# A change to a kernel

A Trainium2 kernel in raw Bass. Each change is traced through the code before it is run; then its result is given, and at the end why.

## The inputs

From the reference program:

~~~python
kernel_name = 'mk_cond_seq_d2_seqx_r8_97dd11'
~~~

The reference program's inputs, by name, type and shape:

~~~text
x: float32 [16, 128, 144]
cond_1152: float32 [16, 144]
L0_cond_W_qkv: float32 [144, 432]
L0_cond_b_qkv: float32 [432]
L0_cond_W_proj: float32 [144, 144]
L0_cond_b_proj: float32 [144]
L0_cond_W_fc1: float32 [144, 576]
L0_cond_b_fc1: float32 [576]
L0_cond_W_fc2: float32 [576, 144]
L0_cond_b_fc2: float32 [144]
L0_cond_W_ada: float32 [144, 864]
L0_cond_b_ada: float32 [864]
L1_cond_P: float32 [144, 64]
L1_cond_W: float32 [2016, 144]
L1_cond_b: float32 [2016]
~~~

## The kernel

This version passes the check below. Parts that the changes do not touch are left out, as marked.

~~~python
from contextlib import ExitStack
from math import factorial
import concourse.bass as bass
from concourse import mybir
ALU = mybir.AluOpType
ACT = mybir.ActivationFunctionType
AX = mybir.AxisListType
F32 = mybir.dt.float32
BF16 = mybir.dt.bfloat16
I32 = mybir.dt.int32
class Links:
    def __init__(self, eng, sem, apart=None):
        self.eng, self.sem, self.base, self.n, self.apart = eng, sem, 0, 0, apart
    def link(self, ins):
        self.n += 1
        ins.then_inc(self.sem, 1)
        wait(self.eng, self.sem, self.base + self.n, self.apart)
    def mark(self, ins):
        self.n += 1
        ins.then_inc(self.sem, 1)
        return self.n
    def need(self, mark):
        wait(self.eng, self.sem, self.base + mark, self.apart)
    def paired(self, body, per, first, loop_first, loop_last, last):
        for b in range(first, loop_first):
            body(b, b % 2)
        with self.eng.Fori(loop_first // 2, (loop_last + 1) // 2) as i:
# ... lines 28 to 33 left out
        self.n += per * (loop_last - loop_first + 1)
        for b in range(loop_last + 1, last + 1):
            body(b, b % 2)
def wait(eng, sem, value, apart=None):
    if isinstance(value, int) and value <= 0:
        return
    eng.wait_ge(sem, value)
    if apart is not None and not isinstance(value, int):
        eng.sem_inc(apart, 1)
def adaln_block_then_rotation(nc, x, cond, W_qkv, b_qkv, W_proj, b_proj, W_fc1, b_fc1, W_fc2, b_fc2,
                              W_ada, b_ada, P, W, bvec, gates_dram, out):
    B, L, C = x.shape
    H = 16
    D = C // H
    FF = W_fc1.shape[1]
    RD = P.shape[1]
    NSK = W.shape[0]
    EPS = 1e-6
    SCALE = float(D) ** -0.5
    C1, C2 = 128, C - 128
    K2 = C2 + 1
    SL = 64
    NP6 = 6 * D
    NC = B // 2
    FK = FF // 128
    FR = FF - 128 * FK
    WP = 126
    WK = NSK // WP
    QB = RD // B
    N_ID, N_ALL, N_FILL = 8, 11, 21
    SQ = 4
    DEG = 12
    THETA = 1.58
    XSQ = 12
    assert B >= DEG + SQ and L == 128 and NSK == RD * (RD - 1) // 2 and WP * WK == NSK and B % 2 == 0
    with ExitStack() as ctx:
        def sb(name, shape, dt=F32):
            return ctx.enter_context(nc.sbuf_tensor(name, shape, dt))
        def sem(name):
            return ctx.enter_context(nc.semaphore(name))
        bank = [ctx.enter_context(nc.psum_tensor(f"bank{i}", [128, 512], F32)) for i in range(8)]
# ... lines 75 to 116 left out
        QT = [[sb(f"QT{p}{n}", [128, H // 4, 128], BF16) for n in range(2)] for p in range(2)]
        KT = [[sb(f"KT{p}{n}", [128, 2, H // 4, 128], BF16) for n in range(2)] for p in range(2)]
        v144 = sb("v144", [128, C])
        V = [sb(f"V{p}", [128, H, 32]) for p in range(2)]
        nmax = sb("nmax", [128, 2, 8])
        nmr = sb("nmr", [128, 2, 8])
        NM = sb("NM", [128, 2, SL], BF16)
        NMT = sb("NMT", [128, 128], BF16)
        E = sb("E", [128, 4, 4, 128])
        Osb = sb("Osb", [128, 512])
        rsum = sb("rsum", [128, 128])
        ON = sb("ON", [128, 4, 128])
# ... lines 129 to 134 left out
        UT = sb("UT", [128, C])
        U1, U2 = sb("U1", [C1, RD]), sb("U2", [C2, RD])
        ET = sb("ET", [RD, 2, RD])
        PT = sb("PT", [RD, C])
        Z = sb("Z", [128, 3 * RD])
# ... lines 140 to 173 left out
        (s_xn, s_xnT, s_hT, s_qkv, s_qk32, s_v144, s_V, s_hi, s_rest, s_mid, s_lo, s_QKp, s_QKT, s_S, s_max, s_nm,
         s_nmT, s_NMT, s_ST, s_E, s_pv, s_on, s_proj, s_x1, s_st1) = (
            sem(n) for n in ("s_xn", "s_xnT", "s_hT", "s_qkv", "s_qk32", "s_v144", "s_V", "s_hi", "s_rest", "s_mid", "s_lo",
                             "s_QKp", "s_QKT", "s_S", "s_max", "s_nm", "s_nmT", "s_NMT", "s_ST", "s_E", "s_pv",
                             "s_on", "s_proj", "s_x1", "s_st1"))
        s_zm, s_sel, s_Grow, s_Gstep, s_root, s_Brow, s_Bstep, s_O, s_sums, s_rsum, s_div, s_pr = (
            sem(n) for n in ("s_zm", "s_sel", "s_Grow", "s_Gstep", "s_root", "s_Brow", "s_Bstep", "s_O", "s_sums", "s_rsum", "s_div", "s_pr"))
        s_diag, s_dred, s_usc, s_ETp, s_ET, s_UTp, s_UT, s_Up, s_U, s_Mp, s_M = (
            sem(n) for n in ("s_diag", "s_dred", "s_usc", "s_ETp", "s_ET", "s_UTp", "s_UT", "s_Up", "s_U", "s_Mp", "s_M"))
# ... lines 183 to 185 left out
        def slot(h):
            g, p = h // 2, h % 2
            return g, p, 2 * (g // 4) + p, g % 4
        def head(q, i):
            return 2 * (4 * (q // 2) + i) + q % 2
        def within(b, first, last):
            return not isinstance(b, int) or first <= b <= last
        def normalizing(b):
            return within(b, -2, B - 3)
        def prepares(b):
            return within(b, -1, B - 2)
        def scoring(b):
            return within(b, 0, B - 1)
        def weighing(b):
            return within(b, 1, B)
        def closing(b):
            return within(b, 2, B + 1)
        ATTENTION = (-2, 2, DEG - 1, B + 1)
        MLP = (-1, 4, B - 3, B + 2)
        def only(b, step):
            return isinstance(b, int) and b == step
        def term(b):
            return within(b, 2, DEG)
        def squaring(b):
            return isinstance(b, int) and DEG + 2 <= b < DEG + 2 + SQ
        def parts_of(stack, first, n, step):
            slots = stack[:, :, 0:NP6].rearrange("p h (s d) -> p h s d", d=D)
            return slots[:, :, first:first + (n - 1) * step + 1:step, :]
        PLACES = (((0, 3, 1), (3, 2, 2), (4, 1, 1)), ((2, 3, 1), (0, 2, 5), (1, 1, 1)))
        def heads_of(t, which):
            return t[:, which, :].rearrange("p (h a d) -> p h a d", h=H, a=1)
# ... lines 217 to 247 left out
            def store(b):
                wait(sp, m_out, b + 1)
                sp.dma_start(out[bass.ds(b, 1), :, :].rearrange("a t c -> t (a c)"),
                             x_all[:, bass.ds(b, 1), :].rearrange("p a c -> p (a c)")).then_inc(s_out, 16)
# ... lines 252 to 256 left out
        def _(pool):
# ... lines 258 to 260 left out
            def make(ins, done):
                made[done] = made.get(done, 0) + 1
                ins.then_inc(done, 1)
                pool.wait_ge(done, made[done])
            def diagonal(t, own=slice(0, 128)):
                size = t.shape[1]
                make(nc.gpsimd.affine_select(out=t, in_=zeros[own, 0:size], compare_op=ALU.not_equal, fill=1.0,
                                             base=0, pattern=[[-1, size]], channel_multiplier=1), k_id)
            def below_diagonal(t, own, fill):
                make(nc.gpsimd.affine_select(out=t, in_=zeros[own, 0:RD], compare_op=ALU.is_ge, fill=fill,
                                             base=0, pattern=[[1, RD]], channel_multiplier=-1), k_id)
# ... lines 272 to 295 left out
            assert made[k_all] == N_ALL
            def inverse_roots(first, last, seen, n, done):
                wait(pool, seen, n, s_apart[0])
                var = mv[:, first:last, 1:2].rearrange("p b a -> p (b a)")
                link(nc.gpsimd.tensor_scalar(rstd[:, first:last], var, EPS, None, ALU.add))
                nc.gpsimd.tensor_tensor(rstd[:, first:last], rstd[:, first:last], mhalf[:, first:last],
                                        ALU.pow).then_inc(done, 1)
            inverse_roots(0, B, s_var1, 1, s_rstd1)
            def rest(b, which, stack):
                wait(pool, s_hi, 2 * b + 1 + which, s_apart[0])
                wait(pool, s_lo, 2 * b, s_apart[0])
                nc.gpsimd.tensor_tensor(heads_of(res, which), heads_of(qk32, which),
                                        parts_of(stack, PLACES[which][0][0], 1, 1), ALU.subtract).then_inc(s_rest, 1)
            def low(b, which, stack):
                wait(pool, s_mid, 2 * b + 1 + which, s_apart[0])
                nc.gpsimd.tensor_tensor(parts_of(stack, *PLACES[which][2]), heads_of(res, which),
                                        parts_of(stack, PLACES[which][1][0], 1, 1), ALU.subtract).then_inc(s_lo, 1)
            def selector(k, n):
                wait(pool, s_Brow, k - 3, s_apart[0])
                nc.gpsimd.tensor_copy(sel[:, n, :], ident[:, bass.ds(k, 1)].to_broadcast([128, 128])).then_inc(s_sel, 1)
            def square_root(k):
                wait(pool, s_Gstep, k + 1, s_apart[0])
                at = bass.ds(k, 1)
                link(nc.gpsimd.tensor_tensor(root[:, at], rec[:, at], mhalf[:, 0:1], ALU.pow))
                nc.gpsimd.tensor_tensor(nroot2[:, at], root[:, at], mtwo[:, :], ALU.mult).then_inc(s_root, 1)
            def masked_column(k):
                wait(pool, s_Bstep, k, s_apart[0])
                nc.gpsimd.tensor_tensor(zm[:, :], Z[:, bass.ds(k + 2 * RD, 1)], negmask[:, bass.ds(k, 1)],
                                        ALU.mult).then_inc(s_zm, 1)
            def coefficient(b):
                nc.gpsimd.tensor_tensor(ckI[:, :], ident[:, :], coef[:, bass.ds(b - 2, 1)].to_broadcast([128, 128]),
                                        ALU.mult).then_inc(s_ck, 1)
            def spread_values(b, parity):
                wait(pool, s_v144, b + 1, s_apart[0])
                wait(pool, s_pv, 4 * b - 4, s_apart[0])
                nc.gpsimd.tensor_copy(V[parity][:, :, 0:D], v144[:, :].rearrange("p (h d) -> p h d", h=H)).then_inc(s_V, 1)
            def added(b):
                wait(pool, s_pr, b + 2, s_apart[0])
                xb = x_all[:, bass.ds(b, 1), :].rearrange("p a c -> p (a c)")
                nc.gpsimd.tensor_tensor(xb, xb, tmp[:, :], ALU.add).then_inc(s_x1, 1)
            def scales_of_U():
                pool.wait_ge(s_Bstep, RD)
                nc.gpsimd.tensor_tensor(dG[:, :], Z[:, 0:RD], eye2[:, :], ALU.mult).then_inc(s_diag, 1)
                nc.gpsimd.tensor_tensor(dB[:, :], Z[:, 2 * RD:3 * RD], eye2[:, :], ALU.mult).then_inc(s_diag, 1)
                pool.wait_ge(s_dred, 2)
                link(nc.gpsimd.tensor_tensor(usc[:, 2:3], usc[:, 0:1], mhalf[:, 0:1], ALU.pow))
                link(nc.gpsimd.tensor_scalar(usc[:, 3:4], usc[:, 1:2], 0.0, -2.0, ALU.is_ge, ALU.mult))
                nc.gpsimd.tensor_scalar(usc[:, 0:1], usc[:, 3:4], 1.0, usc[:, 2:3], ALU.add, ALU.mult).then_inc(s_usc, 1)
            def attention(b, parity):
                for q in range(4):
                    if q == 1 and only(b, B):
                        scales_of_U()
                        inverse_roots(0, B - 2, s_var2, 1, s_rstd2)
                    if q == 3 and closing(b):
                        added(b - 2)
                    if scoring(b):
                        square_root(QB * b + q)
                        masked_column(QB * b + q)
                    if q == 0 and term(b):
                        coefficient(b)
                    if q == 0 and prepares(b):
                        rest(b + 1, 0, qs)
                        rest(b + 1, 1, ks)
                    if q == 1 and prepares(b):
                        low(b + 1, 0, qs)
                        low(b + 1, 1, ks)
                    if scoring(b) and not (isinstance(b, int) and b == B - 1 and q > 0):
                        selector(QB * b + q + 3, (q + 3) % 4)
                    if q == 0 and scoring(b):
                        spread_values(b, parity)
            for k in range(3):
                selector(k, k)
            lk.paired(attention, QB, *ATTENTION)
            inverse_roots(B - 2, B, s_var2, 2, s_rstd2)
        @block.scalar
        def _(act):
            lk = Links(act, o_act)
            link = lk.link
            act.dma_start(wada1[:, :], W_ada[0:C1, :]).then_inc(s_lda, 16)
            act.dma_start(wada2[0:C2, :], W_ada[C1:C, :]).then_inc(s_lda, 16)
            act.dma_start(wada2[C2:K2, :], b_ada.rearrange("(a n) -> a n", a=1)).then_inc(s_lda, 16)
            for p in range(2):
                act.dma_start(p1[:, p, :], P[0:C1, :]).then_inc(s_ldP, 16)
                act.dma_start(p2[:, p, :], P[C1:C, :]).then_inc(s_ldP, 16)
            act.dma_start(wqkv1[:, :], W_qkv[0:C1, :]).then_inc(s_ldq, 16)
            act.wait_ge(k_pad, 1)
            act.dma_start(wqkv2[0:C2, :], W_qkv[C1:C, :]).then_inc(s_ldq, 16)
            act.dma_start(wqkv2[C2:K2, :], b_qkv.rearrange("(a n) -> a n", a=1)).then_inc(s_ldq, 16)
            act.wait_ge(s_ldc, 16)
            nc.scalar.activation(sexp[:, :], cond_sb[:, :], ACT.Exp, scale=-1.0).then_inc(s_sil, 1)
            act.wait_ge(k_all, 6)
            nc.scalar.activation(headsel[:, :, :, :].rearrange("p a g t -> p (a g) t"),
                                 hs[:, :, :].rearrange("p a (g t) -> p (a g) t", t=1).to_broadcast([128, 16, 128]),
                                 ACT.Copy).then_inc(k_head, 1)
            for n in range(4):
                wait(act, s_wTp, n + 1)
                nc.scalar.activation(wskT1[:, 504 * n:504 * n + 504], bank[2 * (n % 2)][:, 0:504], ACT.Copy).then_inc(s_wTd1, 1)
            def evacuated(M, bk, seen, n, done):
                act.wait_ge(seen, n)
                nc.scalar.activation(M[:, :, :].rearrange("p c n -> p (c n)"), bank[bk][:, :], ACT.Copy).then_inc(done, 1)
            def generator_entries(first, last):
                for n in range(first, last):
                    wait(act, s_vP, n + 1)
                    nc.scalar.activation(v[:, 1 + 504 * n:505 + 504 * n], bank[5 - 2 * (n % 2)][0:B, 0:504],
                                         ACT.Copy).then_inc(s_v, 1)
            def modulated(b, tp, done, free, freed, row, src):
                wait(act, tp, b + 1)
                wait(act, free, freed)
                for t, m, n in ((hT1[:, :], mod1, C1), (hT2[0:C2, :], mod2, C2)):
                    nc.scalar.activation(t, src[0:n, (0 if n == C1 else 128):(128 if n == C1 else 256)], ACT.Identity,
                                         bias=m[:, row, bass.ds(b, 1)], scale=m[:, row + 1, bass.ds(b, 1)]).then_inc(done, 1)
            def attention(b, parity):
                if weighing(b):
                    act.wait_ge(s_nmT, b)
                    wait(act, s_ST, 4 * b - 4)
                    nc.scalar.activation(NMT[:, :], bank[0][:, 256:320].bitcast(BF16), ACT.Copy).then_inc(s_NMT, 1)
                if prepares(b):
                    wait(act, s_qkv, b + 2)
                    wait(act, s_rest, 2 * b + 2)
                    nc.scalar.activation(qk32[:, 0, :], bank[1][:, 0:C], ACT.Copy, scale=SCALE).then_inc(s_qk32, 1)
                    nc.scalar.activation(qk32[:, 1, :], bank[1][:, C:2 * C], ACT.Copy).then_inc(s_qk32, 1)
                if scoring(b):
                    stacks_transposed(b, parity, 1)
                if prepares(b):
                    wait(act, s_QKp, 2 * b + 2)
                    wait(act, s_qk32, 2 * b + 4)
                    for which, stack in enumerate((qs, ks)):
                        place = PLACES[which][0]
                        nc.scalar.activation(parts_of(stack, *place), heads_of(qk32, which).to_broadcast([128, H, place[1], D]),
                                             ACT.Copy).then_inc(s_hi, 1)
                if only(b, -1):
                    generator_entries(3, 4)
                if closing(b):
                    act.wait_ge(s_pv, 4 * b - 4)
                    nc.scalar.activation(Osb[:, :], bank[5][:, :], ACT.Copy).then_inc(s_O, 1)
                if weighing(b):
                    exponentials(b - 1, 0)
                if prepares(b):
                    for which, stack in enumerate((qs, ks)):
                        place = PLACES[which][1]
                        wait(act, s_rest, 2 * b + 3 + which)
                        nc.scalar.activation(parts_of(stack, *place), heads_of(res, which).to_broadcast([128, H, place[1], D]),
                                             ACT.Copy).then_inc(s_mid, 1)
                if weighing(b):
                    exponentials(b - 1, 1)
                if squaring(b):
                    evacuated(Xm, 0, s_Xp, b - DEG - 1, s_X)
                    evacuated(Ym, 2, s_Xp, b - DEG - 1, s_Y)
                if only(b, B + 1):
                    modulated(0, m_xnT, m_hT, m_fc1, 0, 2, bank[0])
                if prepares(b):
                    wait(act, s_V, b + 1)
                    nc.scalar.activation(v144[:, :], bank[1][:, 2 * C:3 * C], ACT.Copy).then_inc(s_v144, 1)
                    stacks_transposed(b + 1, 1 - parity, 0)
                if term(b):
                    evacuated(Ym, 0, s_typ, b - 1, s_Y)
                if only(b, DEG + 1):
                    evacuated(Xm, 0, s_typ, DEG, s_X)
                if weighing(b):
                    exponentials(b - 1, 2)
                if normalizing(b):
                    modulated(b + 2, s_xnT, s_hT, s_qkv, b + 2, 0, bank[0])
                if weighing(b):
                    exponentials(b - 1, 3)
            def exponentials(b, q):
                act.wait_ge(s_ST, 4 * b + q + 1)
                wait(act, s_sums, b)
                nc.scalar.activation(E[:, q, :, :].rearrange("p i t -> p (i t)"), bank[4][:, :],
                                     ACT.Exp).then_inc(s_E, 1)
            def stacks_transposed(b, parity, n):
                wait(act, s_QKp, 2 * b + n + 1)
                wait(act, s_ST, 4 * b - 6 + 2 * n)
                nc.scalar.activation(QT[parity][n][:, :, :].rearrange("p g t -> p (g t)"),
                                     bank[2][:, 0:256].bitcast(BF16), ACT.Copy).then_inc(s_QKT, 1)
                for p in range(2):
                    own = slice(64 * p, 64 * p + 64)
                    nc.scalar.activation(KT[parity][n][own, p, :, :].rearrange("p g t -> p (g t)"),
                                         bank[2][own, 256:512].bitcast(BF16), ACT.Copy).then_inc(s_QKT, 1)
            act.wait_ge(s_mod, 4)
            act.wait_ge(k_all, N_ALL)
            act.wait_ge(k_fill, N_FILL)
            generator_entries(0, 3)
            lk.paired(attention, 0, *ATTENTION)
            def gelu(b, parity):
                wait(act, m_fc1, b + 1)
                wait(act, m_fc2, b - 1)
                nc.scalar.activation(gT[parity][:, 0:FK, :].rearrange("p k t -> p (k t)"), bank[1][:, :],
                                     ACT.Gelu_apprx_tanh).then_inc(m_gT, 1)
                nc.scalar.activation(gT[parity][0:FR, FK, :], bank[2][0:FR, 0:128], ACT.Gelu_apprx_tanh).then_inc(m_gT, 1)
            def mlp(b, parity):
                if within(b, 0, B - 1):
                    gelu(b, parity)
                if within(b, 0, B - 2):
                    modulated(b + 1, m_xnT, m_hT, m_fc1, b + 1, 2, bank[0])
            lk.paired(mlp, 0, *MLP)
        @block.vector
        def _(dve):
            lk = Links(dve, o_dve)
            link = lk.link
            TT, TS, STT = nc.vector.tensor_tensor, nc.vector.tensor_scalar, nc.vector.scalar_tensor_tensor
            def flat(t):
                return t[:, :, :].rearrange("p c n -> p (c n)")
            def fill(t, value):
                nc.vector.memset(t, value).then_inc(k_fill, 1)
            fill(wskT2[:, :], 0.0)
            fill(wproj[:, :, :], 0.0)
            fill(sT2[:, :], 1.0)
            fill(mhalf[:, :], -0.5)
            fill(mtwo[:, :], -2.0)
            fill(v[:, 0:1], 0.0)
            fill(ones[:, :], 1.0)
            fill(A0[:, :, :], 0.0)
            for p in range(2):
                fill(halves[64 * p:64 * p + 64, 0:128], 0.0)
            fill(hs[:, :, :], 0.0)
            fill(hT2[:, :], 1.0)
            fill(qs[:, :, :], 0.0)
            fill(ks[:, :, :], 0.0)
            fill(NM[:, :, :], 0.0)
            for p in range(2):
                fill(V[p][:, :, :], 0.0)
                fill(gT[p][:, FK, :], 1.0)
            fill(sumsel[:, :, :], 1.0)
            fill(sumrow[:, :, :], 0.0)
            for k in range(DEG - 1):
                lk.mark(nc.vector.memset(coef[:, k:k + 1], 1.0 / factorial(DEG - 2 - k)))
            for i in range(XSQ):
                lk.mark(nc.vector.memset(limit[:, i:i + 1], 2 * (THETA * 2 ** (SQ + i)) ** 2))
                lk.mark(nc.vector.memset(halving[:, i:i + 1], 0.5 ** (i + 1)))
            dve.wait_ge(k_fill, N_FILL)
            for p in range(2):
                lk.mark(nc.vector.memset(V[p][:, :, D:D + 1], 1.0))
                lk.mark(nc.vector.memset(halves[64 * p:64 * p + 64, 64 * p:64 * p + 64], 1.0))
            link(nc.vector.memset(sumsel[:, :, 0:4], 0.0))
            for q in range(4):
                ins = nc.vector.memset(sumsel[:, q, q:q + 1], 1.0)
            link(ins)
            dve.wait_ge(k_id, N_ID)
            dve.wait_ge(s_Gp, 1)
            nc.vector.tensor_copy(Z[:, 0:RD], bank[7][:, 0:RD]).then_inc(s_Z, 1)
            nc.vector.tensor_copy(Z[:, 2 * RD:3 * RD], bank[7][:, RD:2 * RD]).then_inc(s_Z, 1)
            nc.vector.tensor_copy(Z[:, RD:2 * RD], eye2[:, :]).then_inc(s_Z, 1)
            nc.vector.tensor_copy(PT[:, :], bank[7][0:RD, 2 * RD:2 * RD + C]).then_inc(s_Z, 1)
            dve.wait_ge(s_sil, 1)
            link(TS(sexp[:, :], sexp[:, :], 1.0, None, ALU.add))
            link(nc.vector.reciprocal(sexp[:, :], sexp[:, :]))
            TT(sil[:, :], cond_sb[:, :], sexp[:, :], ALU.mult).then_inc(s_sil, 1)
            dve.wait_ge(s_sTp, 1)
            dve.wait_ge(k_id, N_ID)
            nc.vector.tensor_copy(sT1[:, :], bank[6][0:C1, 0:B]).then_inc(s_sT, 1)
            nc.vector.tensor_copy(sT2[0:C2, :], bank[6][0:C2, B:2 * B]).then_inc(s_sT, 1)
            for n in range(4):
                wait(dve, s_wTp, n + 1)
                nc.vector.tensor_copy(wskT2[0:C2, 504 * n:504 * n + 504],
                                      bank[1 + 2 * (n % 2)][0:C2, 0:504]).then_inc(s_wTd2, 1)
                dve.wait_ge(s_ldx[n], 16)
                for b in range(4 * n, 4 * n + 4):
                    ins = nc.vector.bn_stats(stats[:, b, :], x_all[:, b, :])
            link(ins)
            for b in range(B):
                ins = nc.vector.bn_aggr(mv[:, b, :], stats[:, b, :])
            ins.then_inc(s_var1, 1)
# ... lines 558 to 566 left out
            def triangles():
                dve.wait_ge(s_LP, 1)
                TT(A0[:, :, 0:RD - 1].rearrange("p c i -> p i c"),
                   bank[4][:, 0:(RD - 1) * NC].rearrange("p (i c) -> p i c", c=NC),
                   lower[:, 0:RD - 1].rearrange("p (i a) -> p i a", a=1).to_broadcast([128, RD - 1, NC]),
                   ALU.mult).then_inc(s_L, 1)
            def generator():
                dve.wait_ge(s_LTp, 1)
                link(TT(flat(Bm), flat(A0), bank[6][:, :], ALU.subtract))
                link(TT(flat(A0), flat(Bm), flat(Bm), ALU.mult))
                nc.vector.tensor_reduce(rowsq[:, :], A0[:, :, :], AX.X, ALU.add).then_inc(s_rsq, 1)
# ... lines 578 to 581 left out
                def each(t):
                    return t[:, :].rearrange("p (a i) -> p a i", a=1).to_broadcast([128, NC, XSQ])
# ... lines 584 to 593 left out
            def any_over():
                dve.wait_ge(s_anyp, 1)
                link(nc.vector.tensor_reduce(nsc[0:32, 0:1], bank[6][0:32, NC:2 * NC], AX.X, ALU.add))
                nc.vector.tensor_copy(flag[0:1, 0:1], nsc[0:1, 0:1]).then_inc(s_flag, 1)
                dve.wait_ge(s_flag, 1)
                dve.sem_inc(s_pr, 1)
# ... lines 600 to 622 left out
            def normalized(b, free, done):
                wait(dve, free, b)
                TS(xn[:, :], x_all[:, bass.ds(b, 1), :].rearrange("p a c -> p (a c)"),
                   mv[:, bass.ds(b, 1), 0:1].rearrange("p a c -> p (a c)"), rstd[:, bass.ds(b, 1)],
                   ALU.subtract, ALU.mult).then_inc(done, 1)
# ... lines 628 to 657 left out
            def gated(b):
                dve.wait_ge(s_proj, b + 1)
                TT(tmp[:, :], bank[6][:, 0:C],
                   gates[:, bass.ds(b, 1), 0:C].rearrange("p a c -> p (a c)"), ALU.mult).then_inc(s_pr, 1)
            def statistics(b):
                dve.wait_ge(s_x1, b + 1)
                nc.vector.bn_stats(stats[:, bass.ds(b, 1), :].rearrange("p a c -> p (a c)"),
                                   x_all[:, bass.ds(b, 1), :].rearrange("p a c -> p (a c)")).then_inc(s_st1, 1)
            def reciprocal_sums(b):
                dve.wait_ge(s_sums, b + 1)
                nc.vector.reciprocal(rsum[:, :], bank[6][:, 0:128]).then_inc(s_rsum, 1)
            def divided(b):
                dve.wait_ge(s_O, b + 1)
                dve.wait_ge(s_div, b + 1)
                TT(ON[:, :, :].rearrange("p q t -> p (q t)"), Osb[:, :], bank[6][:, :], ALU.mult).then_inc(s_on, 1)
            def variances(first, last):
                dve.wait_ge(s_st1, last)
                for b in range(first, last):
                    ins = nc.vector.bn_aggr(mv[:, b, :], stats[:, b, :])
                ins.then_inc(s_var2, 1)
            def transposed_E():
                dve.wait_ge(s_ETp, 1)
                for p in range(2):
                    nc.vector.tensor_copy(ET[:, p, :], bank[1][0:RD, 512 - RD:512]).then_inc(s_ET, 1)
                dve.wait_ge(s_diag, 2)
                nc.vector.tensor_reduce(usc[:, 0:1], dG[:, :], AX.X, ALU.add).then_inc(s_dred, 1)
                nc.vector.tensor_reduce(usc[:, 1:2], dB[:, :], AX.X, ALU.add).then_inc(s_dred, 1)
            def scaled_UT():
                dve.wait_ge(s_UTp, 1)
                dve.wait_ge(s_usc, 1)
                TS(UT[:, :], bank[1][:, 0:C], usc[:, 0:1], None, ALU.mult).then_inc(s_UT, 1)
            def U_copied():
                dve.wait_ge(s_Up, 1)
                nc.vector.tensor_copy(U1[:, :], bank[1][:, 0:RD]).then_inc(s_U, 1)
                nc.vector.tensor_copy(U2[:, :], bank[1][0:C2, RD:2 * RD]).then_inc(s_U, 1)
            def attention(b, parity):
                for q in range(4):
                    if scoring(b):
                        dve.wait_ge(s_S, 4 * b + q + 1)
                        nc.vector.tensor_reduce(nmax[:, q % 2, 4 * (q // 2):4 * (q // 2) + 4],
                                                bank[3][:, :].rearrange("p (i m) -> p i m", i=4),
                                                AX.X, ALU.max, negate=True).then_inc(s_max, 1)
                    if q == 3 and closing(b):
                        gated(b - 2)
                    if q == 3 and scoring(b):
                        maxima_parts(b)
                    if scoring(b) or q == 0 and within(b, 0, B):
                        eliminations(QB * b + q, scoring(b), not (isinstance(b, int) and QB * b + q == 0))
                    if q == 0 and closing(b):
                        reciprocal_sums(b - 2)
                    if q == 1 and closing(b):
                        divided(b - 2)
                    if q == 2 and normalizing(b):
                        normalized(b + 2, s_xnT, s_xn)
                    if q == 3 and closing(b):
                        statistics(b - 2)
                    if q == 0 and only(b, B):
# ... lines 715 to 735 left out
            def maxima_parts(b):
                dve.wait_ge(s_max, 4 * b + 4)
                wait(dve, s_nmT, b)
                parts = NM[:, :, 0:24].rearrange("p s (g r) -> p s g r", r=3)
                link(nc.vector.tensor_copy(parts[:, :, :, 0], nmax[:, :, :]))
                link(TT(nmr[:, :, :], nmax[:, :, :], parts[:, :, :, 0], ALU.subtract))
                link(nc.vector.tensor_copy(parts[:, :, :, 1], nmr[:, :, :]))
                TT(parts[:, :, :, 2], nmr[:, :, :], parts[:, :, :, 1], ALU.subtract).then_inc(s_nm, 1)
# ... lines 744 to 746 left out
            def products_evacuated(p):
                dve.wait_ge(s_Mp, p + 1)
                for n in range(3):
                    cnt = 3 if n < 2 else 2
                    dst = M_all[:, :, :].rearrange("d (c b) n -> d c b n", b=2)[:, 3 * n:3 * n + cnt, p, :]
                    nc.vector.tensor_copy(dst, bank[5 + n][0:RD, 0:cnt * C].rearrange(
                        "d (c n) -> d c n", c=cnt)).then_inc(s_M, 1)
# ... lines 754 to 782 left out
        def _(pe):
# ... lines 784 to 787 left out
            def twice(t):
                return t.rearrange("p a n -> p (a n)")
# ... lines 790 to 810 left out
                    cols = slice(col * C + c0, col * C + c0 + n)
                    dst = bank[6][0:n, o + B * kind:o + B * kind + B]
                    mm(dst, wada1[:, cols], sT1[:, :], start=True, stop=False)
                    mm(dst, wada2[:, cols], sT2[0:K2, :], start=False, stop=True)
            for n, col in enumerate((2, 5)):
                dst = bank[6][0:B, 128 + C * n:128 + C * n + C]
                mm(dst, sT1[:, :], wada1[:, col * C:col * C + C], start=True, stop=False)
                ins = mm(dst, sT2[0:K2, :], wada2[:, col * C:col * C + C], start=False, stop=True)
            ins.then_inc(s_adaP, 1)
            def generator_entries(first, last):
                for n in range(first, last):
                    wait(pe, s_v, n - 1)
                    dst = bank[5 - 2 * (n % 2)][0:B, 0:504]
                    mm(dst, sT1[:, :], wskT1[:, 504 * n:504 * n + 504], start=True, stop=False)
                    mm(dst, sT2[:, :], wskT2[:, 504 * n:504 * n + 504], start=False, stop=True).then_inc(s_vP, 1)
            def both(c):
                for p in range(2):
                    yield slice(64 * p, 64 * p + 64), slice(RD * c, RD * c + RD)
            def product(bk, lhs, rhs):
                for c in range(NC):
                    for own, cols in both(c):
                        ins = mm(bank[bk][own, cols], lhs[own, c, :], rhs[own, c, :], start=True, stop=True)
                return ins
            def windows(first, last):
                for i in range(first, last):
                    at = (RD - 1) * i - i * (i - 1) // 2 - i
                    for p in range(2):
                        ins = mm(bank[4][64 * p:64 * p + RD, NC * i:NC * i + NC], v[:, at:at + RD],
                                 ident[0:B, p:B:2], start=True, stop=True)
                if last == RD - 1:
                    ins.then_inc(s_LP, 1)
            def matrices_T(M, bk, done):
                for c in range(NC):
                    for own, cols in both(c):
                        ins = mm(bank[bk][own, cols], M[own, c, :], eye2[own, :], start=True, stop=True)
                ins.then_inc(done, 1)
            def horner(b):
                pe.wait_ge(s_ck, b - 1)
                pe.wait_ge(s_Y, b - 1)
                wait(pe, s_NMT, b)
                mm(bank[0][:, :], ckI[:, :], eye8[:, :, :].rearrange("p c n -> p (c n)"), start=True, stop=False)
                for c in range(NC):
                    for own, cols in both(c):
                        ins = mm(bank[0][own, cols], Bm[own, c, :], Ym[own, c, :], start=False, stop=(c == NC - 1))
                ins.then_inc(s_typ, 1)
            def squared(b):
                pe.wait_ge(s_X, b - DEG - 1)
                pe.wait_ge(s_Y, b - 2)
                wait(pe, s_NMT, min(b, B))
                wait(pe, s_QKT, min(6 * b + 6, 6 * B))
                product(0, Ym, Xm)
                product(2, Xm, Ym).then_inc(s_Xp, 1)
            def transposed(b, src_ready, done, free, freed):
                wait(pe, src_ready, b + 1)
                wait(pe, free, freed)
                pe.transpose(bank[0][:, 0:128], xn[:, 0:C1], ident[:, :])
                pe.transpose(bank[0][0:C2, 128:256], xn[:, C1:C], ident[:, :]).then_inc(done, 1)
            def qkv(b):
                pe.wait_ge(s_hT, 2 * b + 2)
                wait(pe, s_qk32, 2 * b)
                wait(pe, s_v144, b)
                mm(bank[1][:, 0:3 * C], hT1[:, :], wqkv1[:, :], start=True, stop=False)
                mm(bank[1][:, 0:3 * C], hT2[:, :], wqkv2[:, :], start=False, stop=True).then_inc(s_qkv, 1)
            def stacks_T(b, n):
                wait(pe, s_lo, 2 * b + 2)
                wait(pe, s_QKT, 6 * b + 3 * n)
                for which, stack in enumerate((qs, ks)):
                    for g in range(4):
                        h = 2 * (4 * n + g)
                        at = 256 * which + 64 * g
                        ins = pe.transpose(bank[2][:, at:at + 64].bitcast(BF16),
                                           stack[:, h:h + 2, :].rearrange("p h s -> p (h s)"), identb[:, :])
                ins.then_inc(s_QKp, 1)
            def scores(q, b, parity):
                wait(pe, s_QKT, 6 * b + (2, 3, 5, 6)[q])
                wait(pe, s_max, 4 * b + q)
                for i in range(4):
                    ins = mm(bank[3][:, 128 * i:128 * i + 128], QT[parity][q // 2][:, i, :],
                             KT[parity][q // 2][:, q % 2, i, :], start=True, stop=True)
                ins.then_inc(s_S, 1)
            def scores_T(q, b, parity):
                wait(pe, s_NMT, b + 1)
                wait(pe, s_E, 4 * b + q)
                for i in range(4):
                    dst = bank[4][:, 128 * i:128 * i + 128]
                    mm(dst, KT[parity][q // 2][:, q % 2, i, :], QT[parity][q // 2][:, i, :], start=True, stop=False)
                    ins = mm(dst, headsel[:, q % 2, 4 * (q // 2) + i, :], NMT[:, :], start=False, stop=True)
                ins.then_inc(s_ST, 1)
            def values(q, b, parity):
                wait(pe, s_E, 4 * b + q + 1)
                if q == 0:
                    wait(pe, s_O, b)
                    pe.wait_ge(s_V, b + 1)
                for i in range(4):
                    own, cols = slice(32 * i, 32 * i + 32), slice(128 * q, 128 * q + 128)
                    ins = mm(bank[5][own, cols], V[parity][:, head(q, i), :], E[:, q, i, :], start=True, stop=True)
                ins.then_inc(s_pv, 1)
            def sums(b):
                wait(pe, s_pr, b + 1)
                for q in range(4):
                    for i in range(4):
                        own = slice(32 * i, 32 * i + 32)
                        ins = mm(bank[6][own, 0:128], sumsel[:, q, :], E[:, q, i, :],
                                 start=(q == 0), stop=(q == 3))
                ins.then_inc(s_sums, 1)
            def division(b):
                pe.wait_ge(s_rsum, b + 1)
                for q in range(4):
                    ins = mm(bank[6][:, 128 * q:128 * q + 128], sumrow[:, q, :], rsum[:, :], start=True, stop=True)
                ins.then_inc(s_div, 1)
            def G_row(k, n):
                pe.wait_ge(s_sel, k + 1)
                wait(pe, s_Gstep, k)
                wait(pe, s_Bstep, k - 1)
                mm(bank[7][:, 0:2 * RD], sel[:, n, :], Z[:, 0:2 * RD], start=True, stop=True).then_inc(s_Grow, 1)
            def B_row(k, n):
                wait(pe, s_Bstep, k)
                mm(bank[7][:, 2 * RD:3 * RD], sel[:, n, :], Z[:, 2 * RD:3 * RD], start=True, stop=True).then_inc(s_Brow, 1)
            def projection(b):
                pe.wait_ge(s_on, b + 1)
                for q in range(4):
                    ins = mm(bank[6][:, 0:C], ON[:, q, :], wproj[:, q, :], start=(q == 0), stop=(q == 3))
                ins.then_inc(s_proj, 1)
            def more_squarings():
                pe.wait_ge(s_flag, 1)
                pe.wait_ge(s_X, 1 + SQ)
                pe.wait_ge(s_Y, DEG + SQ)
                pe.wait_ge(s_E, 4 * B)
                pe.wait_ge(s_O, B)
                asked = pe.value_load(flag[0:1, 0:1])
                with pe.If(asked > 0):
                    pe.sem_inc(s_xs, 1)
                    with pe.Fori(0, XSQ) as i:
                        wait(pe, s_xs, i + 1, s_apart[1])
                        for c in range(NC):
                            for own, cols in both(c):
                                mm(bank[4][own, cols], Ym[own, c, :], Xm[own, c, :], start=True, stop=True)
                                ins = mm(bank[5][own, cols], Xm[own, c, :], Ym[own, c, :], start=True, stop=True)
                        ins.then_inc(s_xsp, 1)
            def attention(b, parity):
                for q in range(4):
                    if scoring(b):
                        scores(q, b, parity)
                    k = QB * b + q
                    if q == 0:
                        if weighing(b):
                            pe.wait_ge(s_nm, b)
                            wait(pe, s_NMT, b - 1)
                            wait(pe, s_hT, min(2 * b + 4, 2 * B) if isinstance(b, int) else 2 * b + 4)
                            pe.transpose(bank[0][:, 256:320].bitcast(BF16), NM[:, :, :].rearrange("p s n -> p (s n)"),
                                         identb[:, :]).then_inc(s_nmT, 1)
                        if prepares(b):
                            qkv(b + 1)
                        if scoring(b):
                            stacks_T(b, 1)
                        if only(b, 1):
                            pe.wait_ge(s_L, 1)
                            pe.wait_ge(s_gsb, 1)
                            matrices_T(A0, 6, s_LTp)
                    if scoring(b):
                        G_row(k, q)
                    if (scoring(b) or q == 0 and within(b, 0, B)) and not (isinstance(b, int) and k == 0):
                        B_row(k - 1, (q + 3) % 4)
                    if q == 0 and closing(b):
                        values(3, b - 2, parity)
                        sums(b - 2)
                    if q == 2 and prepares(b):
                        if squaring(b):
                            pe.wait_ge(s_Y, b - 1)
                        stacks_T(b + 1, 0)
                    if q == 3 and normalizing(b):
                        wait(pe, s_NMT, b)
                        if term(b):
                            pe.wait_ge(s_Y, b)
                        if only(b, DEG + 1):
                            pe.wait_ge(s_X, 1)
                        transposed(b + 2, s_xn, s_xnT, s_hT, 2 * b + 4)
                    if q and weighing(b):
                        values(q - 1, b - 1, 1 - parity)
                    if q == 1 and only(b, B + 1):
                        squared(b)
                    if q == 1 and closing(b):
                        division(b - 2)
                    if weighing(b):
                        scores_T(q, b - 1, 1 - parity)
                    if q == 0 and only(b, B):
                        pe.wait_ge(s_Bstep, RD)
                        pe.wait_ge(s_v144, B)
                        pe.transpose(bank[1][0:RD, 512 - RD:512], Z[0:RD, RD:2 * RD], ident[0:RD, 0:RD]).then_inc(s_ETp, 1)
                    if q == 1 and only(b, B):
                        pe.wait_ge(s_ET, 2)
                        mm(bank[1][:, 0:C], twice(ET[:, :, :]), PT[:, :], start=True, stop=True).then_inc(s_UTp, 1)
                    if q == 2 and only(b, B + 1):
                        pe.wait_ge(s_X, 1 + SQ)
                        transposed(0, m_xn, m_xnT, m_hT, 0)
                    if q == 2 and closing(b):
                        projection(b - 2)
                    if q == 2 and only(b, B + 1):
                        more_squarings()
                    if q == 2 and only(b, B):
                        pe.wait_ge(s_UT, 1)
                        pe.transpose(bank[1][:, 0:RD], UT[0:RD, 0:C1], ident[0:RD, 0:RD])
                        pe.transpose(bank[1][0:C2, RD:2 * RD], UT[0:RD, C1:C], ident[0:RD, 0:RD]).then_inc(s_Up, 1)
                    if only(b, -1) and q == 0:
                        generator_entries(3, 4)
                    if only(b, -1) and q < 2:
                        pe.wait_ge(s_v, 3 + q)
                        windows(16 * q, 16 * q + 16)
                    if only(b, 0):
                        windows(32 + 8 * q, min(40 + 8 * q, RD - 1))
                    if q == 1 and term(b):
                        horner(b)
                    if q == 1 and only(b, DEG + 1):
                        pe.wait_ge(s_Y, DEG)
                        pe.wait_ge(s_NMT, b)
                        matrices_T(Ym, 0, s_typ)
                    if q == 1 and squaring(b) and b < B + 1:
                        squared(b)
                    if q == 1 and only(b, 1):
                        pe.wait_ge(s_rsq, 1)
                        mm(bank[6][:, 0:NC], halves[:, :], rowsq[:, :], start=True, stop=True).then_inc(s_frp, 1)
                    if q == 3 and only(b, 1):
                        pe.wait_ge(s_Bs, 1)
                        mm(bank[6][0:32, NC:2 * NC], ones[:, :], over[:, :, 0], start=True, stop=True).then_inc(s_anyp, 1)
                        pe.wait_ge(s_ldp, 16 * 17)
            pe.wait_ge(s_wTd1, 4)
            pe.wait_ge(s_wTd2, 4)
            pe.wait_ge(s_ldb, 16)
            generator_entries(0, 3)
            pe.wait_ge(s_ldq, 48)
            pe.wait_ge(k_all, N_ALL)
            pe.wait_ge(k_more, 1)
            pe.wait_ge(k_head, 1)
            pe.wait_ge(s_Z, 4)
            paired(pe, attention, *ATTENTION)
            def products(p):
                if p == 0:
                    pe.wait_ge(s_R, 1)
                    pe.wait_ge(s_pr, B + 1)
                else:
                    pe.wait_ge(s_M, 3)
                own = slice(64 * p, 64 * p + 64)
                for c in range(NC):
                    ins = mm(bank[5 + c // 3][0:RD, C * (c % 3):C * (c % 3) + C], Xm[own, c, :], UT[own, :],
                             start=True, stop=True)
                ins.then_inc(s_Mp, 1)
            def fc1(b):
                wait(pe, m_hT, 2 * b + 2)
                wait(pe, m_gT, 2 * b)
                for k in range(FK + 1):
                    n = 128 if k < FK else FR
                    dst = bank[1][:, 128 * k:128 * k + 128] if k < FK else bank[2][0:FR, 0:128]
                    mm(dst, wfc1a[:, 128 * k:128 * k + n], hT1[:, :], start=True, stop=False)
                    ins = mm(dst, wfc1b[:, 128 * k:128 * k + n], hT2[:, :], start=False, stop=True)
                ins.then_inc(m_fc1, 1)
            def fc2(b, parity):
                wait(pe, m_gT, 2 * b + 2)
                wait(pe, m_x2, b)
                for k in range(FK):
                    mm(bank[3][:, 0:C], gT[parity][:, k, :], wfc2a[:, k, :], start=(k == 0), stop=False)
                mm(bank[3][:, 0:C], gT[parity][0:FR + 1, FK, :], wfc2b[:, :], start=False, stop=True).then_inc(m_fc2, 1)
            def x2_T(b, parity):
                wait(pe, m_x2, b + 1)
                wait(pe, m_xT, 2 * b)
                pe.transpose(bank[4][:, 0:128], x2[parity][:, 0:C1], ident[:, :])
                pe.transpose(bank[4][0:C2, 128:256], x2[parity][:, C1:C], ident[:, :]).then_inc(m_x2T, 1)
            def projected(b):
                wait(pe, m_xT, 2 * b + 2)
                wait(pe, m_zT, b)
                mm(bank[5][0:RD, 0:128], U1[:, :], xT1[:, :], start=True, stop=False)
                mm(bank[5][0:RD, 0:128], U2[:, :], xT2[:, :], start=False, stop=True).then_inc(m_z, 1)
            def rotated(b):
                wait(pe, m_zT, b + 1)
                wait(pe, m_out, b)
                mm(bank[6][:, 0:C], zT[:, :], M_all[:, bass.ds(b, 1), :].rearrange("p a c -> p (a c)"),
                   start=True, stop=True).then_inc(m_rot, 1)
            def mlp(b, parity):
                if within(b, 0, B - 1):
                    fc1(b)
                if within(b, 0, B - 2):
                    transposed(b + 1, m_xn, m_xnT, m_hT, 2 * b + 2)
                if within(b, 3, B + 2):
                    rotated(b - 3)
# ... lines 1094 to 1106 left out
def paired(eng, body, *steps):
    Links(eng, None).paired(body, 0, *steps)
_INS = ["x", "cond_1152", "L0_cond_W_qkv", "L0_cond_b_qkv", "L0_cond_W_proj", "L0_cond_b_proj", "L0_cond_W_fc1",
        "L0_cond_b_fc1", "L0_cond_W_fc2", "L0_cond_b_fc2", "L0_cond_W_ada", "L0_cond_b_ada", "L1_cond_P", "L1_cond_W",
        "L1_cond_b"]
def kernel(**inputs):
# ... lines 1113 to 1118 left out
    for name in _INS:
        a = _np.ascontiguousarray(inputs[name])
        arrays[f"in_{name}_dram"] = a
        args.append(nc.dram_tensor(f"in_{name}_dram", a.shape, _mybir.dt.from_np(a.dtype), kind="ExternalInput").ap())
    B, L, C = inputs["x"].shape
    args.append(nc.dram_tensor("gates_dram", (B, 2 * C), _mybir.dt.float32, kind="Internal").ap())
    args.append(nc.dram_tensor("out_dram", (B, L, C), _mybir.dt.float32, kind="ExternalOutput").ap())
# ... lines 1126 to 1129 left out
~~~

## The check

Each version is built for the chip and then run in the instruction-level simulator with its race detector on. The run must end, and the outputs must be finite and agree with the reference within bounds. A version can fail by a data race, a semaphore race, a deadlock, NaN or inf, wrong values, a read of memory that it has not written, or a refusal by the build. The simulator fills memory that was never written with NaN and refuses most reads of bytes that still belong to an earlier tile.

## Change 1, to the kernel above

~~~diff
--- before.py
+++ after.py
@@ -414,8 +414,6 @@
                     wait(act, s_rest, 2 * b + 2)
                     nc.scalar.activation(qk32[:, 0, :], bank[1][:, 0:C], ACT.Copy, scale=SCALE).then_inc(s_qk32, 1)
                     nc.scalar.activation(qk32[:, 1, :], bank[1][:, C:2 * C], ACT.Copy).then_inc(s_qk32, 1)
-                if scoring(b):
-                    stacks_transposed(b, parity, 1)
                 if prepares(b):
                     wait(act, s_QKp, 2 * b + 2)
                     wait(act, s_qk32, 2 * b + 4)
@@ -457,6 +455,8 @@
                     modulated(b + 2, s_xnT, s_hT, s_qkv, b + 2, 0, bank[0])
                 if weighing(b):
                     exponentials(b - 1, 3)
+                if prepares(b):
+                    stacks_transposed(b + 1, 1 - parity, 1)
             def exponentials(b, q):
                 act.wait_ge(s_ST, 4 * b + q + 1)
                 wait(act, s_sums, b)
@@ -905,14 +905,15 @@
                     own, cols = slice(32 * i, 32 * i + 32), slice(128 * q, 128 * q + 128)
                     ins = mm(bank[5][own, cols], V[parity][:, head(q, i), :], E[:, q, i, :], start=True, stop=True)
                 ins.then_inc(s_pv, 1)
-            def sums(b):
+            def sums(b, first, last):
                 wait(pe, s_pr, b + 1)
-                for q in range(4):
+                for q in range(first, last):
                     for i in range(4):
                         own = slice(32 * i, 32 * i + 32)
                         ins = mm(bank[6][own, 0:128], sumsel[:, q, :], E[:, q, i, :],
                                  start=(q == 0), stop=(q == 3))
-                ins.then_inc(s_sums, 1)
+                if last == 4:
+                    ins.then_inc(s_sums, 1)
             def division(b):
                 pe.wait_ge(s_rsum, b + 1)
                 for q in range(4):
@@ -952,6 +953,8 @@
                     if scoring(b):
                         scores(q, b, parity)
                     k = QB * b + q
+                    if q == 0 and closing(b):
+                        sums(b - 2, 0, 3)
                     if q == 0:
                         if weighing(b):
                             pe.wait_ge(s_nm, b)
@@ -961,8 +964,6 @@
                                          identb[:, :]).then_inc(s_nmT, 1)
                         if prepares(b):
                             qkv(b + 1)
-                        if scoring(b):
-                            stacks_T(b, 1)
                         if only(b, 1):
                             pe.wait_ge(s_L, 1)
                             pe.wait_ge(s_gsb, 1)
@@ -973,7 +974,7 @@
                         B_row(k - 1, (q + 3) % 4)
                     if q == 0 and closing(b):
                         values(3, b - 2, parity)
-                        sums(b - 2)
+                        sums(b - 2, 3, 4)
                     if q == 2 and prepares(b):
                         if squaring(b):
                             pe.wait_ge(s_Y, b - 1)
@@ -985,6 +986,8 @@
                         if only(b, DEG + 1):
                             pe.wait_ge(s_X, 1)
                         transposed(b + 2, s_xn, s_xnT, s_hT, 2 * b + 4)
+                    if q == 3 and prepares(b):
+                        stacks_T(b + 1, 1)
                     if q and weighing(b):
                         values(q - 1, b - 1, 1 - parity)
                     if q == 1 and only(b, B + 1):
~~~

### Trace

1. Hunks, in order.
   - ACT: `stacks_transposed(b, parity, 1)` leaves the early part of step b (bank 2, QT/KT[parity][1], `s_QKp`, `s_ST`, `s_QKT`).
   - ACT: `stacks_transposed(b + 1, 1 - parity, 1)` is added at the end of step b, under `prepares`.
   - PE: `sums` takes a q range, and `s_sums` is incremented only when `last == 4` (bank 6, E, `s_pr`).
   - PE: `sums(b - 2, 0, 3)` is added at q=0, right after `scores`.
   - PE: `stacks_T(b, 1)` leaves q=0 (bank 2, `s_lo`, `s_QKT`, `s_QKp`).
   - PE: `sums(b - 2, 3, 4)` follows `values(3, b - 2)`.
   - PE: `stacks_T(b + 1, 1)` is added at q=3, after `transposed`.

2. Trip counts. The old calls ran under `scoring`, b=0..15, for stacks 0..15. The new ones run under `prepares`, b=-1..14, for b+1=0..15. That is 16 each on both engines. Inside the Fori (steps 2 to 11) both predicates are true. Buffer parity for b+1 is `1 - parity`, as in the n=0 call. PE still produces (b,0) as `s_QKp` 2b+1 and (b,1) as 2b+2; ACT raises `s_QKT` to 6b+3, then 6b+6. The `(2, 3, 5, 6)[q]` waits in `scores` keep their meaning.

3. Can the new PE `stacks_T` block for ever? At step b it waits for `s_lo` 2b+4, already met at q=2 by `stacks_T(b + 1, 0)`, and for `s_QKT` 6b+9, the three copies of (b+1,0). Before those copies ACT needs:
   - `s_ST` up to 4b-2, from `scores_T` at q=1;
   - `s_QKp` 2b+3, from PE q=2;
   - `s_V` b+1, whose producer needs `s_pv` 4b-4, from `values(3, b - 2)` at q=0;
   - in squaring steps 14 to 16, `s_Xp` from q=1.

   All of these are issued before PE q=3. The other ACT waits ahead of the copies, among them `s_rest` and `s_O` work, are upstream of the same `s_lo` or of q=0. No cycle appears here.

4. Can ACT's tail block? After (b+1,0), ACT runs `evacuated` in steps 2 to 13 (`s_typ`, PE q=1), exp 2 (`s_ST` 4b-1, PE q=2), `modulated(b + 2)` (`s_xnT` b+3, issued at q=3 just before `stacks_T(b + 1, 1)`), exp 3 (`s_ST` 4b) and the new copy (`s_QKp` 2b+4, `s_ST` 4(b+1)-6+2 = 4b). PE reaches `scores_T(3, b - 1)` after waiting, among others, for `s_E` 4b-1, which exp 2 gives, and none of its waits up to there is for the new copy. At b=-1 `stacks_T(0, 1)` needs `s_lo` 2 and `s_QKT` 3; both come in that step, and ACT's `s_ST` value is negative and skipped. At b=14 the values are 32 and 93, with `s_ST` 56. No deadlock.

5. Is QT/KT[1-parity][1] overwritten while read? Its previous tenant is attention b-1, whose last readers are `scores(3, b - 1)` in step b-1 and `scores_T(3, b - 1)` in step b. The latter brings `s_ST` to 4b. The Trainium skill's TensorE page says matmuls complete in program order, so that count covers every earlier reader. At b=1 the copy for attention 2 waits for `s_ST` 4, all of attention 0. At b=0 the buffer is new and the wait value is 0. The copy now lands earlier relative to attention b, but that uses the other parity. Closed by `wait(act, s_ST, 4 * b - 6 + 2 * n)`.

6. Bank 2. (b+1,1) overwrites (b+1,0) only after `s_QKT` 6b+9. The next writer, (b+2,0), waits for 6(b+2) = 6b+12, after the new copy. `squared(b)` also writes bank 2, with `min(6 * b + 6, 6 * B)`: at b=14 it waits for 90, the count after (14,1), copied at the end of step 13; at b=15 for 96; at b=16 and 17 for 96. At b=14 its result in bank 2 is evacuated under `s_Y` before `stacks_T(15, 0)`, which waits for `s_Y` 13, and (15,1) follows that. No two tenants meet, nor PE write with ACT read.

7. The stacks qs/ks: may parts of b+1 overwrite parts of b before the transpose of (b,1)? The hi copies still wait for `s_QKp` 2b+2, which is exactly (b,1). Mid follows `s_rest`, which follows `s_hi`; low follows `s_mid`. In the other direction (b+1,1) reads after `s_lo` 2b+4, so all three parts are present.

8. Did the removed calls order anything else? Old ACT waited for `s_ST` 4b-4 early in step b; the NMT copy still waits for that number. `scores(2, b)` waits for `s_QKT` 6b+5 itself. At b=1 `matrices_T` keeps its `s_L` and `s_gsb` waits. The bank 0 writers keep their `s_NMT`, `s_hT`, `s_Y` and `s_X` waits.

9. Split sums, data. `sums(b - 2, 0, 3)` reads E[:,0..2] of attention b-2. There is no `s_E` wait in it; is one owed? PE ran `values(0..2, b - 2)` in step b-1, the last with `s_E` 4(b-2)+3. That covers E[0..2]. E[3] is read after `values(3, b - 2)` waits for 4(b-2)+4. Overwriting E by exp(b-1,0) needs `s_sums` b-1, incremented by the q=3 part only. Closed.

10. Split sums, accumulation. Each quadrant `own` gets `start` at q=0 and adds at q=1..3. Between the halves PE writes bank 0 (NM transpose), bank 1 (qkv), bank 7 (rows) and bank 5 (`values`). `matrices_T(A0, 6, ...)` is step 1 only, while sums starts at step 2. By the Trainium skill's PSUM page a start clears only its own bank and quadrants, so the written bits in bank 6 survive and the four terms add up.

11. Split sums, the earlier `s_pr` wait: a cycle? In step b it needs `s_pr` >= b-1, that is the one extra `sem_inc` plus gated(0..b-3). `gated(b - 3)` stands on DVE in step b-1, q=3, after a reduce needing `s_S` 4b and before `maxima_parts` and that q's eliminations. It needs `s_proj` b-2 from PE step b-1, q=2. At b=3: `s_pr` 2, from gated(0). At b=17: 16, from gated(13) in DVE step 16; PE step 17 had nothing active before sums anyway. NM transpose, qkv and G_row of step b are not upstream of it.

12. At b=2 it needs `s_pr` 1, from `any_over`, whose call is left out. Could it sit in DVE step 2 behind an elimination that needs G_row(8), now after this wait? DVE's printed order puts `reciprocal_sums(0)` (needing `s_sums` 1) straight after q=0's eliminations, and the left-out lines of the loop come after it. A call there would already have been circular before the change, since old sums waited for the same `s_pr`. So `any_over` precedes, served by PE's `s_anyp` in step 1. The body of `eliminations` is left out; B_row(k-1) being issued at step k fits its arguments.

13. Bank 6 readers: gated(b-3) is finished by `s_pr`, and divided(b-3) finished before the projection that waited for `s_on`. At b=2 the reader of bank 6 columns 0:NC is behind `s_Bs`, which PE waited for. No collision.

14. Legality: the same instructions, operands and dtypes; no new buffer. `s_QKp` and `s_sums` keep PE as sole incrementer and `s_QKT` keeps ACT, so no new ambiguity in waits arises.

15. Weighing: no fault follows from the printed lines. The riskiest new access is ACT's early write of QT/KT[1-parity][1], closed by `s_ST` 4b; next is the early `s_pr` wait, closed by gated(b-3) lying wholly behind step b-1. The remaining doubt is in the left-out DVE lines. The forecast is a pass.

Verdict before the run: it passes the check (chance of passing: 90 in 100).

### Result

The version passed the check.

## Why change 1 passed

A near version deadlocked:

~~~text
DeadlockException: Deadlock detected!
simulate(): machine quiescent with 42 timeline(s) still parked — deadlock:
  core 0 I-1851: parked on SemWait { wait: SyncWait { sync_type: semaphore, id: 146, ant_name: Some("s_anyp"), wait_mode: sem_ge_imm, wait_value: Some(1), wait_reg: None }, receive_overhead_ns: 7 }
  core 0 I-304: parked on SemWait { wait: SyncWait { sync_type: semaphore, id: 192, ant_name: Some("s_Gstep"), wait_mode: sem_ge_reg, wait_value: None, wait_reg: Some("Pool_tmp_301") }, receive_overhead_ns: 8 }
[cut]
~~~

From that version to this one:

~~~diff
--- before.py
+++ after.py
@@ -415,6 +415,4 @@
                     nc.scalar.activation(qk32[:, 0, :], bank[1][:, 0:C], ACT.Copy, scale=SCALE).then_inc(s_qk32, 1)
                     nc.scalar.activation(qk32[:, 1, :], bank[1][:, C:2 * C], ACT.Copy).then_inc(s_qk32, 1)
-                if scoring(b):
-                    stacks_transposed(b, parity, 1)
                 if prepares(b):
                     wait(act, s_QKp, 2 * b + 2)
@@ -458,4 +456,6 @@
                 if weighing(b):
                     exponentials(b - 1, 3)
+                if prepares(b):
+                    stacks_transposed(b + 1, 1 - parity, 1)
             def exponentials(b, q):
                 act.wait_ge(s_ST, 4 * b + q + 1)
@@ -954,4 +954,6 @@
                         scores(q, b, parity)
                     k = QB * b + q
+                    if q == 0 and closing(b):
+                        sums(b - 2, 0, 3)
                     if q == 0:
                         if weighing(b):
@@ -963,13 +965,10 @@
                         if prepares(b):
                             qkv(b + 1)
-                    if scoring(b):
-                        G_row(k, q)
-                    if q == 0:
-                        if scoring(b):
-                            stacks_T(b, 1)
                         if only(b, 1):
                             pe.wait_ge(s_L, 1)
                             pe.wait_ge(s_gsb, 1)
                             matrices_T(A0, 6, s_LTp)
+                    if scoring(b):
+                        G_row(k, q)
                     if (scoring(b) or q == 0 and within(b, 0, B)) and not (isinstance(b, int) and k == 0):
                         B_row(k - 1, (q + 3) % 4)
@@ -988,4 +987,6 @@
                             pe.wait_ge(s_X, 1)
                         transposed(b + 2, s_xn, s_xnT, s_hT, 2 * b + 4)
+                    if q == 3 and prepares(b):
+                        stacks_T(b + 1, 1)
                     if q and weighing(b):
                         values(q - 1, b - 1, 1 - parity)
@@ -996,6 +997,4 @@
                     if weighing(b):
                         scores_T(q, b - 1, 1 - parity)
-                    if q == 3 and weighing(b):
-                        sums(b - 1, 0, 3)
                     if q == 0 and only(b, B):
                         pe.wait_ge(s_Bstep, RD)
~~~

The weakest place is the wait inside the advanced half, `wait(pe, s_pr, b + 1)`. PE waits in issue order, so whatever feeds `s_pr` must not need a later PE instruction.

The first unit of `s_pr` is `dve.sem_inc(s_pr, 1)` in `any_over`, behind `dve.wait_ge(s_anyp, 1)`. PE raises `s_anyp` only in step 1 at q=3, under `if q == 3 and only(b, 1):`.

The near version called `sums(b - 1, 0, 3)` under `if q == 3 and weighing(b):`, ahead of that block. At b=1 it waits for `s_pr` 1 before PE issues the matmul that raises `s_anyp`: a closed cycle. The message shows I-1851 parked on `s_anyp` 1, likely DVE in `any_over`. I-304, parked on `s_Gstep`, is likely a Pool follower.

Here the first call is `sums(b - 2, 0, 3)` under `if q == 0 and closing(b):`, so it starts at b=2, after the step-1 matmul. Later calls wait for `s_pr` b-1, which is one unit plus gated(0) to gated(b-3), the last of them in DVE step b-1. The deciding rule comes from the code: a wait must not precede, on its own queue, the work that feeds it. The moved `stacks_T` also holds, since its 6b+9 copies need only earlier PE work.

On a chip. No chip run of this version is shown, and a pass in the simulator leaves that open.

The trace in hindsight. Steps 11 and 12 decided it: they asked whether the early `s_pr` wait could close a cycle and placed `s_anyp` in PE step 1, which is what the near version broke.

Step 11 is false at "16, from gated(13)": `s_pr` 16 is one unit plus 15 from gated(0) to gated(14), and gated(14) runs in DVE step 16. The conclusion stands.

Step 3 is false at "in squaring steps 14 to 16": the copies run under `prepares`, which ends at b=14, so only step 14 has an `s_Xp` wait ahead of them.

Step 12 rested on the left-out call of `any_over` and on the left-out body of `eliminations`; the pass settles that no cycle runs through them in this version.

To carry over. When part of a PE accumulation is moved earlier, take its semaphore wait at the first trip and check that no producer of that count, one-off increments included, depends on a PE instruction issued after the wait.
